# A change to a kernel

A Trainium2 kernel in raw Bass. Each change is traced through the code before it is run; then its result is given, and at the end why.

## The inputs

From the reference program:

~~~python
kernel_name = 'mk_flamingo_gated_d1_seqx_r4_baa6c3'
~~~

The reference program's inputs, by name, type and shape:

~~~text
x: float32 [64, 128, 256]
ctx_1024: float32 [64, 128, 256]
mask_BxS2_bf0: bool [64, 128]
g_xattn: float32 [1]
g_ffn: float32 [1]
L0_xattn_Wq: float32 [256, 1024]
L0_xattn_Wk: float32 [256, 1024]
L0_xattn_Wv: float32 [256, 1024]
L0_xattn_Wo: float32 [1024, 256]
L0_xattn_bo: float32 [256]
L0_ffn_w_gate: float32 [768, 256]
L0_ffn_w_up: float32 [768, 256]
L0_ffn_w_down: float32 [256, 768]
~~~

## The kernel

This version passes the check below. Parts that the changes do not touch are left out, as marked.

~~~python
from contextlib import ExitStack
import concourse.bass as bass
from concourse import mybir
ALU = mybir.AluOpType
ACT = mybir.ActivationFunctionType
F32 = mybir.dt.float32
F32R = mybir.dt.float32r
I16 = mybir.dt.int16
U16 = mybir.dt.uint16
U8 = mybir.dt.uint8
X = mybir.AxisListType.X
ABSMAX = bass.bass_isa.ReduceOp.absmax
P = 128
NB = 4
HD = 64
SCALE = HD ** -0.5
# ... lines 17 to 22 left out
def split(hi, lo):
    return [(hi, hi), (lo, hi), (hi, lo)]
def wait(eng, s, n):
    if not isinstance(n, int) or n > 0:
        eng.wait_ge(s, n)
def attention(nc, x, ctx, mask, g_xattn, wq, wk, wv, wo, bo, w_ffn, ident, x1_d, xn2_d, w_raw, amax_x):
    B, S, D = x.shape
# ... lines 30 to 35 left out
    T = NB * P
    VH = 512
    assert NC == 8 and INNER == 2 * VH
    YC = 3
    jobs = []
    for c in range(NC):
        jobs += [(c, "q", 0)]
        if c == NC - 1:
            jobs += [(c, "t", n) for n in range(KC)]
        jobs += [(c, "k", 0)]
        if c < 2:
            jobs += [(c, "v", 2 * c), (c, "v", 2 * c + 1)]
        elif c < 6:
            jobs += [(c, "v", NB + c - 2)]
        if c == YC:
            jobs += [(c, "y", 0), (c, "y", 1)]
    jobs += [(NC - 1, "t", n) for n in range(KC, 2 * KC)]
    NJ = len(jobs)
    FIRST = 2 * KC
    y_at = jobs.index((YC, "y", 0))
    last_k = jobs.index((NC - 1, "k", 0))
    assert NJ % 2 == 0 and FIRST % 2 == 0 and y_at % 2 == 0
    def first_job(n):
        return NJ - FIRST + n
    def jobs_of(c, kind):
        return [(i, n) for i, (cc, k, n) in enumerate(jobs) if cc == c and k == kind]
    def nth(g, i):
        if isinstance(g, int) and g == G:
            return i % 2, NJ // 2 * G - 1
        skipped = 0 if isinstance(g, int) and (g < 0 or (g == 0 and i < y_at)) else 1
        if isinstance(g, int) and g == G - 1 and i == last_k:
            skipped += KC // 2
        return i % 2, (FIRST + i) // 2 + (NJ // 2) * g - skipped
    with ExitStack() as st:
        def sb(name, shape, dt=F32):
            return st.enter_context(nc.sbuf_tensor(name, shape, dt))
        def sem(name):
            return st.enter_context(nc.semaphore(name))
        w_hi = [sb(f"w{n}_hi", [P, KC * INNER], F32R) for n in "qkvo"]
        w_lo = [sb(f"w{n}_lo", [P, KC * INNER], F32R) for n in "qkvo"]
        x_in = sb("x_in", [P, NB, D])
        ctx_in = sb("ctx_in", [P, NB, D])
        xn = sb("xn", [P, NB, D])
# ... lines 79 to 86 stand in the diff
        probT = sb("probT", [P, 2, NB, P])
        neg_max = sb("neg_max", [P, 2, NB])
        psums = sb("psums", [P, 2, NB])
        rsums = sb("rsums", [P, 2, NB])
        o_hi = sb("o_hi", [P, T], F32R)
        o_lo = sb("o_lo", [P, T], F32R)
        yT_sb = sb("yT_sb", [P, KC, T])
        mask_u8 = sb("mask_u8", [P, NB, P], U8)
        mask_add = sb("mask_add", [P, NB, P])
        causal = sb("causal", [P, P])
        x1 = sb("x1", [P, NB, D])
        xn2 = sb("xn2", [P, NB, D])
        bo_g = sb("bo_g", [P, D])
        tg = sb("tg", [P, 1])
        stats = sb("stats", [P, NB, 6])
        mean = sb("mean", [P, NB])
        stats2 = sb("stats2", [P, NB, 6])
        mean2 = sb("mean2", [P, NB])
        vare = sb("vare", [P, NB])
        vare2 = sb("vare2", [P, NB])
        m_sum, m_dif, v_sum, m_sq, v_eps = (sb(n, [P, NB]) for n in ("m_sum", "m_dif", "v_sum", "m_sq", "v_eps"))
        rstd = sb("rstd", [P, NB])
        rstd2 = sb("rstd2", [P, NB])
        mhalf = sb("mhalf", [P, NB])
        proj = [st.enter_context(nc.psum_tensor(f"proj{b}", [P, T], F32)) for b in range(2)]
        score = [st.enter_context(nc.psum_tensor(f"score{h}", [P, NB, P], F32)) for h in range(2)]
        trans = st.enter_context(nc.psum_tensor("trans", [P, NB, P], F32))
        pv = st.enter_context(nc.psum_tensor("pv", [P, NB, P], F32))
        yT = [st.enter_context(nc.psum_tensor(f"yT{n}", [P, T], F32)) for n in range(KC)]
        w_loaded = [sem(f"w{n}_loaded") for n in "qkvo"]
        w_high = sem("w_high")
        w_ready = sem("w_ready")
        small_loaded = sem("small_loaded")
        x_loaded = sem("x_loaded")
        ctx_loaded = sem("ctx_loaded")
        mask_loaded = sem("mask_loaded")
        ident_zero = sem("ident_zero")
        consts = sem("consts")
        gate_ready = sem("gate_ready")
        bo_ready = sem("bo_ready")
        stats_done = sem("stats_done")
        var_ready = sem("var_ready")
        rstd_ready = sem("rstd_ready")
        xn_ready = sem("xn_ready")
        xres_ready = sem("xres_ready")
        mask_ready = sem("mask_ready")
# ... lines 133 to 138 stand in the diff
        exp_done = sem("exp_done")
        recip_done = sem("recip_done")
        normed = sem("normed")
        transposed = sem("transposed")
        probT_copied = [sem(f"probT_copied{h}") for h in range(2)]
        pv_done = sem("pv_done")
        out_high = sem("out_high")
        out_split = sem("out_split")
        yT_copied = sem("yT_copied")
        wo_done = sem("wo_done")
        stats2_done = sem("stats2_done")
        var2_ready = sem("var2_ready")
        rstd2_ready = sem("rstd2_ready")
        xn2_ready = sem("xn2_ready")
        x1_stored = sem("x1_stored")
        xn2_stored = sem("xn2_stored")
        W1 = w_raw.shape[1] // 3
        NBLK = W1 // WBLOCK
        w_int = sb("w_int", [P, W1], I16)
        w_max = sb("w_max", [P, NBLK])
        w_scale = sb("w_scale", [P, NBLK])
        w_inv = sb("w_inv", [P, NBLK])
        ffn_loaded = sem("ffn_loaded")
        dequantised = sem("dequantised")
        def wait_x1(eng, g):
            if isinstance(g, int) and g == 0:
                return
            for i, n in jobs_of(YC, "y"):
                b, before = nth(g, i)
                eng.wait_ge(copied[b], before + 1)
        def drive(eng, step):
            for c in range(NC):
                step(0, c)
            with eng.Fori(1, G - 1) as i:
                for c in range(NC):
                    step(i, c)
            for c in range(NC):
                step(G - 1, c)
# ... lines 177 to 187 left out
        def _(sp):
# ... lines 189 to 192 left out
            def load_mask(g):
                rows = mask[bass.ds(g * NB, NB)].rearrange("(o b) k -> o b k", o=1)
                sp.dma_start(mask_u8[:], rows.broadcast_to([P, NB, P])).then_inc(mask_loaded, 16)
# ... lines 196 to 214 left out
            def load_next(g):
                sp.wait_ge(mask_ready, g + 1)
                sp.wait_ge(projected[1], nth(g, 1)[1])
# ... lines 218 to 224 left out
            for n, w in enumerate(w_ffn):
# ... lines 226 to 235 left out
        def _(gp):
# ... lines 237 to 251 left out
            def step(g, c):
                u, new, soft, old, more = parts(g, c)
                if soft:
                    for h in range(2):
                        gp.wait_ge(recip_done, 2 * (u - 1) + h + 1)
                        pr = prob[:, (c + 1) % 2, h]
                        gp.tensor_tensor(pr, pr, rsums[:, h, :].rearrange("p (b o) -> p b o", o=1).broadcast_to([P, NB, P]),
                                         ALU.mult).then_inc(normed, 1)
                if c == YC and new:
                    gp.wait_ge(x_loaded, 16 * (g + 1))
                    wait_x1(gp, g)
                    gp.tensor_tensor(xres[:], x_in[:], bo_g[:].rearrange("p (o n) -> p o n", o=1).broadcast_to([P, NB, D]),
                                     ALU.add).then_inc(xres_ready, 1)
                if c == YC + 1 and new and not (isinstance(g, int) and g == 0):
                    make_rstd2(g - 1)
                if c == 5 and new and more:
                    make_rstd(g + 1)
            make_rstd(0)
            gp.wait_ge(gate_ready, 1)
            gp.tensor_scalar(bo_g[:], bo_g[:], tg[:, 0:1], None, ALU.mult).then_inc(bo_ready, 1)
            gp.wait_ge(bo_ready, 1)
            drive(gp, step)
            make_rstd2(G - 1)
        @block.scalar
        def _(act):
            def w_high_part(n):
                act.wait_ge(w_loaded[n], 16)
                nc.scalar.activation(w_hi[n][:], w_stage(n), ACT.Copy).then_inc(w_high, 1)
            def high(g, i, n):
                b, before = nth(g, i)
                act.wait_ge(projected[b], before + 1)
                nc.scalar.activation(t_hi[n // KC][:, n % KC, :], proj[b][:], ACT.Copy).then_inc(high_done, 1)
            def exps(u, c, h):
                wait(act, transposed, 2 * (u - 2) + h + 1)
                act.wait_ge(max_done, 2 * u + h + 1)
                wait(act, normed, 2 * (u - 1) + h + 1)
                for b in range(NB):
                    nc.scalar.activation(prob[:, c % 2, h, b, :], masked[:, h, b, :], ACT.Exp,
                                         bias=neg_max[:, h, b:b + 1],
                                         accum_out=psums[:, h, b:b + 1]).then_inc(exp_done, 1)
            def step(g, c):
                u, new, soft, old, more = parts(g, c)
                if new:
                    (i, _), = jobs_of(c, "q")
# ... lines 296 to 302 stand in the diff
                    for i, n in ts[:KC]:
                        high(g, i, n)
                if old:
                    act.wait_ge(transposed, 2 * (u - 2) + 1)
                    wait(act, pv_done, u - 2)
                    nc.scalar.activation(probT[:, 0], trans[:], ACT.Copy).then_inc(probT_copied[0], 1)
                if c == 2 and not (isinstance(g, int) and g == 0):
                    copy_y(g - 1)
                if soft:
                    exps(u - 1, c + 1, 0)
                if new:
                    (i, _), = jobs_of(c, "k")
# ... lines 315 to 321 stand in the diff
                    exps(u - 1, c + 1, 1)
                if nxt:
                    high(g, *ts[KC + 1])
                if old:
                    act.wait_ge(pv_done, u - 1)
                    wait(act, wo_done, u - 2)
                    nc.scalar.activation(o_hi[:], pv[:], ACT.Copy).then_inc(out_high, 1)
            def copy_y(g):
                act.wait_ge(wo_done, NC * (g + 1))
                wait_x1(act, g)
                for k in range(KC):
                    nc.scalar.activation(yT_sb[:, k, :], yT[k][:], ACT.Copy).then_inc(yT_copied, 1)
            w_high_part(0)
            w_high_part(1)
            for n in range(2 * KC):
                high(-1, first_job(n), n)
            w_high_part(2)
            act.wait_ge(small_loaded, 32)
            nc.scalar.activation(tg[:], tg[:], ACT.Tanh).then_inc(gate_ready, 1)
            w_high_part(3)
            drive(act, step)
        @block.vector
        def _(dve):
            def w_low_part(n):
                dve.wait_ge(w_high, n + 1)
                nc.vector.tensor_tensor(w_lo[n][:], w_stage(n), w_hi[n][:].bitcast(F32), ALU.subtract).then_inc(w_ready, 1)
            MOMENTS = NB + 6
            def moments(stats, mean, var_eps, done, n, ready):
                v = nc.vector
                dve.wait_ge(done, n)
                v.tensor_tensor(m_sum[:], stats[:, :, 1], stats[:, :, 4], ALU.add).then_inc(done, 1)
                v.tensor_tensor(m_dif[:], stats[:, :, 1], stats[:, :, 4], ALU.subtract).then_inc(done, 1)
                v.tensor_tensor(v_sum[:], stats[:, :, 2], stats[:, :, 5], ALU.add).then_inc(done, 1)
                dve.wait_ge(done, n + 3)
                v.tensor_scalar(mean[:], m_sum[:], 0.5, None, ALU.mult).then_inc(done, 1)
                v.tensor_tensor(m_sq[:], m_dif[:], m_dif[:], ALU.mult).then_inc(done, 1)
                v.tensor_scalar(v_eps[:], v_sum[:], 1.0 / D, EPS, ALU.mult, ALU.add).then_inc(done, 1)
                dve.wait_ge(done, n + 6)
                v.scalar_tensor_tensor(var_eps[:], m_sq[:], 0.25, v_eps[:], ALU.mult, ALU.add).then_inc(ready, 1)
            def layernorm_stats(g):
                dve.wait_ge(x_loaded, 16 * (g + 1))
                for b in range(NB):
                    nc.vector.bn_stats(stats[:, b, :], x_in[:, b, :]).then_inc(stats_done, 1)
            def layernorm_moments(g):
                moments(stats, mean, vare, stats_done, MOMENTS * g + NB, var_ready)
            def normalise(g):
                dve.wait_ge(rstd_ready, g + 1)
                for b in range(NB):
                    last = nc.vector.tensor_scalar(xn[:, b, :], x_in[:, b, :], mean[:, b:b + 1], rstd[:, b:b + 1],
                                                   ALU.subtract, ALU.mult)
                last.then_inc(xn_ready, 1)
            def low(g, i, n, high_before):
                b, before = nth(g, i)
                dve.wait_ge(high_done, high_before + 1)
                nc.vector.tensor_tensor(t_lo[n // KC][:, n % KC, :], proj[b][:], t_hi[n // KC][:, n % KC, :].bitcast(F32),
                                        ALU.subtract).then_inc(copied[b], 1)
            def step(g, c):
                u, new, soft, old, more = parts(g, c)
                nxt = c == NC - 1 and new and more
                if soft:
                    for h in range(2):
                        n = 2 * (u - 1) + h + 1
                        dve.wait_ge(scored, n)
                        wait(dve, exp_done, NB * (n - 2))
                        nc.vector.tensor_tensor(masked[:, h], score[h][:], mask_add[:], ALU.add).then_inc(masked_done, 1)
                        dve.wait_ge(masked_done, n)
# ... lines 388 to 393 stand in the diff
                        dve.wait_ge(consts, 2)
                    nc.vector.scalar_tensor_tensor(mask_add[:], mask_u8[:], -FMAX,
                                                   causal[:].rearrange("p (o k) -> p o k", o=1).broadcast_to([P, NB, P]),
                                                   ALU.mult, ALU.min).then_inc(mask_ready, 1)
                    dve.wait_ge(mask_ready, g + 1)
                if old:
                    dve.wait_ge(transposed, 2 * (u - 2) + 2)
# ... lines 401 to 406 stand in the diff
                        cols = slice((n // NB) * VH, (n // NB + 1) * VH)
                        nc.vector.tensor_copy(v_sb[:, n % NB, cols], proj[b][:]).then_inc(copied[b], 1)
                if nxt:
                    low(g, *jobs_of(c, "t")[KC], 2 * KC * (g + 1) + KC)
                if c == 6 and new and more:
                    layernorm_moments(g + 1)
# ... lines 413 to 424 stand in the diff
                    dve.wait_ge(out_high, u - 1)
                    wait(dve, wo_done, u - 2)
                    nc.vector.tensor_tensor(o_lo[:], pv[:].rearrange("p b q -> p (b q)"), o_hi[:].bitcast(F32), ALU.subtract).then_inc(out_split, 1)
                if isinstance(g, int):
                    for work, n in beside.get((g, c), []):
                        work(n)
                if ys:
                    residual(g, 1)
                if c == YC + 1 and new and not (isinstance(g, int) and g == 0):
                    second_stats(g - 1)
                if c == 5 and new and more:
                    layernorm_stats(g + 1)
                if c == 6 and new and more:
                    normalise(g + 1)
                if c == YC + 3 and new and not (isinstance(g, int) and g == 0):
                    second_norm(g - 1)
                if c == NC - 1 and new and not (isinstance(g, int) and g == 0):
                    second_max(g - 1)
            def wide(a):
                return a[:].rearrange("p (a o) -> p a o", o=1).broadcast_to([P, NBLK, WBLOCK])
            def blocks(n):
                return w_raw[:, n * W1:(n + 1) * W1].rearrange("p (a b) -> p a b", b=WBLOCK)
            ints = w_int[:].rearrange("p (a b) -> p a b", b=WBLOCK)
            def weight_scales(n):
                dve.wait_ge(ffn_loaded, 48)
                wait(dve, dequantised, 5 * n)
                nc.vector.tensor_reduce(w_max[:], blocks(n), X, ALU.max, apply_absolute_value=True).then_inc(dequantised, 1)
                dve.wait_ge(dequantised, 5 * n + 1)
                nc.vector.tensor_scalar(w_scale[:], w_max[:], 1.0 / WQMAX, TINY, ALU.mult, ALU.max).then_inc(dequantised, 1)
                dve.wait_ge(dequantised, 5 * n + 2)
                nc.vector.reciprocal(w_inv[:], w_scale[:]).then_inc(dequantised, 1)
            def weight_ints(n):
                dve.wait_ge(dequantised, 5 * n + 3)
                nc.vector.tensor_tensor(ints, blocks(n), wide(w_inv), ALU.mult).then_inc(dequantised, 1)
            def weight_values(n):
                dve.wait_ge(dequantised, 5 * n + 4)
                nc.vector.tensor_tensor(blocks(n), ints, wide(w_scale), ALU.mult).then_inc(dequantised, 1)
# ... lines 462 to 464 left out
            def residual(g, n):
                dve.wait_ge(xres_ready, g)
                wait(dve, x1_stored, 16 * (g - 1))
                i, _ = jobs_of(YC, "y")[n]
                b, before = nth(g, i)
                dve.wait_ge(projected[b], before + 1)
                rows = slice(n * NB // 2, (n + 1) * NB // 2)
                nc.vector.scalar_tensor_tensor(x1[:, rows], proj[b][:].rearrange("p (b d) -> p b d", d=D), tg[:, 0:1],
                                               xres[:, rows], ALU.mult, ALU.add).then_inc(copied[b], 1)
# ... lines 474 to 478 left out
            def second_norm(g):
                dve.wait_ge(rstd2_ready, g + 1)
                wait(dve, xn2_stored, 16 * g)
                for b in range(NB):
                    nc.vector.tensor_scalar(xn2[:, b, :], x1[:, b, :], mean2[:, b:b + 1], rstd2[:, b:b + 1],
                                            ALU.subtract, ALU.mult).then_inc(xn2_ready, 1)
# ... lines 485 to 504 left out
        def _(pe):
            pe.wait_ge(consts, 1)
            def product(b, before, stat, mov, n=KC):
                wait(pe, copied[b], before)
                passes = [(k, s, m) for k in range(n) for s, m in split(0, 1)]
                for j, (k, s, m) in enumerate(passes):
                    last = nc.tensor.matmul(proj[b][:], stat(s, k), mov(m, k), start=(j == 0), stop=(j == len(passes) - 1))
                last.then_inc(projected[b], 1)
            def weights_left(g, c, i, n):
                b, before = nth(g, i)
                w, t = (w_hi[n], w_lo[n]), (t_hi[n], t_lo[n])
                product(b, before, lambda s, k: w[s][:, k * INNER + c * P:k * INNER + (c + 1) * P], lambda m, k: t[m][:, k, :])
            def value(g, i, n):
                b, before = nth(g, i)
                e, half = n % NB, n // NB
                t, w = (t_hi[1], t_lo[1]), (w_hi[2], w_lo[2])
                product(b, before, lambda s, k: t[s][:, k, e * P:(e + 1) * P],
                        lambda m, k: w[m][:, k * INNER + half * VH:k * INNER + (half + 1) * VH])
            def transpose_in(g, i, n):
                b, before = nth(g, i)
                if n == 0:
                    pe.wait_ge(xn_ready, g + 2)
                if n == KC:
                    pe.wait_ge(ctx_loaded, 16 * (g + 2))
                wait(pe, copied[b], before)
                src = (xn, ctx_in)[n // KC]
                for e in range(NB):
                    last = nc.tensor.transpose(proj[b][:, e * P:(e + 1) * P], src[:, e, (n % KC) * P:(n % KC + 1) * P], ident[:])
                last.then_inc(projected[b], 1)
            def transpose_prob(u, c, h):
                pe.wait_ge(normed, 2 * u + h + 1)
                wait(pe, probT_copied[1 - h], u + h)
                for b in range(NB):
                    last = nc.tensor.transpose(trans[:, b, :], prob[:, c % 2, h, b, :], ident[:])
                last.then_inc(transposed, 1)
            def times_v(u, c):
                for h in range(2):
                    pe.wait_ge(probT_copied[h], u + 1)
                wait(pe, out_split, u)
                for b in range(NB):
                    for h in range(2):
                        last = nc.tensor.matmul(pv[h * HD:(h + 1) * HD, b, :], v_sb[:, b, c * P + h * HD:c * P + (h + 1) * HD],
                                                probT[:, h, b, :], start=True, stop=True)
                last.then_inc(pv_done, 1)
            def scores(g, c, u):
                for kind in "qk":
                    (i, _), = jobs_of(c, kind)
                    b, before = nth(g, i)
                    pe.wait_ge(copied[b], before + 1)
# ... lines 554 to 565 stand in the diff
                for k in range(KC):
                    for j, (s, m) in enumerate(split(0, 1)):
                        at = c * D + k * P
                        last = nc.tensor.matmul(yT[k][:], w[s][:, at:at + P], o[m][:], start=(c == 0 and j == 0),
                                                stop=(c == NC - 1 and j == 2), skip_group_check=True)
                last.then_inc(wo_done, 1)
            def transpose_y(g, i, n):
                b, before = nth(g, i)
                pe.wait_ge(yT_copied, KC * g)
                wait(pe, copied[b], before)
                for e in range(2):
                    for k in range(KC):
                        last = nc.tensor.transpose(proj[b][:, (e * KC + k) * P:(e * KC + k + 1) * P],
                                                   yT_sb[:, k, (2 * n + e) * P:(2 * n + e + 1) * P], ident[:])
                last.then_inc(projected[b], 1)
            def step(g, c):
                u, new, soft, old, more = parts(g, c)
                co = (c - 2) % NC
                nxt = c == NC - 1 and new and more
                ts = jobs_of(c, "t")
                first = isinstance(g, int) and g == 0 and c == 0
                oldest = not isinstance(g, int) or 3 <= u < U + 3
                if first:
                    pe.wait_ge(w_ready, 1)
                if new:
                    weights_left(g, c, jobs_of(c, "q")[0][0], 0)
                if nxt:
                    transpose_in(g, *ts[0])
                if oldest and c != NC - 2:
                    if isinstance(g, int) and u == 3:
                        pe.wait_ge(w_ready, 4)
                    if c == 3:
                        wait(pe, yT_copied, KC * g)
                    out_product(u - 3, (c - 3) % NC)
                if nxt:
                    transpose_in(g, *ts[1])
                if old:
                    transpose_prob(u - 2, co, 0)
                if first:
                    pe.wait_ge(w_ready, 2)
                if new:
                    weights_left(g, c, jobs_of(c, "k")[0][0], 1)
# ... lines 608 to 615 left out
                if new:
                    for i, n in jobs_of(c, "v"):
                        value(g, i, n)
                ys = jobs_of(c, "y") if new and not (isinstance(g, int) and g == 0) else []
# ... lines 620 to 627 left out
                if new:
# ... lines 629 to 632 left out
            for i, n in jobs_of(YC, "y"):
# ... lines 634 to 650 left out
def product(nc, bank, stat, mov, KC):
    passes = [(k, s, m) for k in range(KC) for s, m in split(0, 1)]
    for j, (k, s, m) in enumerate(passes):
        last = nc.tensor.matmul(bank, stat(s, k), mov(m, k), start=(j == 0), stop=(j == len(passes) - 1))
    return last
def gate_products(nc, w_raw, ident, xn2_d, n_x_d, gate_d, wup, wd, n_x, xT, stage, amax_x, ext_gate, s_x, G):
    I, KC = wup[0].shape[2], wup[0].shape[1]
    D = KC * P
    IC, T = I // P, NB * P
    RING = IC
    W1 = IC * D
    with ExitStack() as st:
        def sb(name, shape, dt=F32):
            return st.enter_context(nc.sbuf_tensor(name, shape, dt))
        def sem(name):
            return st.enter_context(nc.semaphore(name))
# ... lines 667 to 671 left out
        ring = [st.enter_context(nc.psum_tensor(f"ring{n}", [P, T], F32)) for n in range(RING)]
        tr = [st.enter_context(nc.psum_tensor(f"tr{k}", [P, T], F32)) for k in range(KC)]
# ... lines 674 to 699 left out
        def _(sp):
# ... lines 701 to 724 left out
        def _(gp):
# ... lines 726 to 728 left out
        def _(act):
            for n in range(len(w_jobs)):
                act.wait_ge(w_transposed, n + 1)
                to, bank = weights(n, 0)
                nc.scalar.activation(to, bank, ACT.Copy).then_inc(w_high, 1)
            def quantise_x(t, b):
                wait(act, n_x_stored[b], 8 * (t - b))
                wait(act, x_ready, KC * (t - 1))
                for k in range(KC):
                    act.wait_ge(x_transposed, KC * t + k + 1)
                    nc.scalar.activation(n_x[:, b, k, :], tr[k][:], ACT.Copy, scale=inv_x[:, 0:1]).then_inc(x_int, 1)
                wait(act, product_done, IC * (t - 1))
                for k in range(KC):
                    act.wait_ge(x_int, KC * t + k + 1)
                    nc.scalar.activation(xT[b][0][:, k, :], n_x[:, b, k, :], ACT.Copy).then_inc(x_high, 1)
            def step(t, b, last):
                if not last:
                    quantise_x(t + 1, 1 - b)
                for n in range(IC):
# ... lines 748 to 751 left out
                    nc.scalar.activation(stage[b][:, n * T:(n + 1) * T], ring[n][:], ACT.Copy).then_inc(staged, 1)
# ... lines 753 to 756 left out
        def _(dve):
# ... lines 758 to 760 left out
            v.tensor_scalar(s_x[:], a2[:], 1.0 / QMAX, TINY, ALU.mult, ALU.max).then_inc(scale_step, 1)
            dve.wait_ge(scale_step, 1)
            v.reciprocal(inv_x[:], s_x[:]).then_inc(scale_step, 1)
            dve.wait_ge(scale_step, 2)
            for n in range(len(w_jobs)):
                dve.wait_ge(w_high, n + 1)
                to, bank = weights(n, 1)
                v.tensor_tensor(to, bank, weights(n, 0)[0].bitcast(F32), ALU.subtract).then_inc(w_copied, 1)
            def low(t, b):
                wait(dve, product_done, IC * (t - 1))
                for k in range(KC):
                    dve.wait_ge(x_high, KC * t + k + 1)
                    v.tensor_tensor(xT[b][1][:, k, :], n_x[:, b, k, :], xT[b][0][:, k, :].bitcast(F32), ALU.subtract).then_inc(x_ready, 1)
            def extremes(t, b, h):
                dve.wait_ge(staged, IC * t + (h + 1) * HI)
                for e, op in enumerate((ALU.max, ALU.min)):
                    v.tensor_reduce(ext_gate[:, e, bass.ds(2 * t + h, 1)], stage[b][:, h * HI * T:(h + 1) * HI * T],
# ... lines 778 to 786 left out
        def _(pe):
            for n, (kind, m, k, h) in enumerate(w_jobs):
# ... lines 789 to 816 left out
def gate_scales(nc, gate_d, last_gate, ext_gate, s_x, s_g, k_g, k_p, s_p, G, N):
    with ExitStack() as st:
        def sb(name, shape, dt=F32):
            return st.enter_context(nc.sbuf_tensor(name, shape, dt))
        def sem(name):
            return st.enter_context(nc.semaphore(name))
# ... lines 823 to 839 left out
        with ExitStack() as st1:
            block = st1.enter_context(nc.Block())
            @block.gpsimd
            def _(gp):
# ... lines 844 to 846 left out
            def _(act):
                act.wait_ge(step_done, 7)
                nc.scalar.activation(sig_top[:], n_top[:], ACT.Sigmoid, scale=s_g[:, 0:1]).then_inc(top_sig, 1)
            @block.vector
            def _(dve):
# ... lines 852 to 861 left out
                chain(v.tensor_scalar(a4[:], a3[:], s_x[:, 0:1], 1.0 / QMAX, ALU.mult, ALU.mult))
                chain(v.tensor_scalar(s_g[:], a4[:], TINY, None, ALU.max))
                chain(v.reciprocal(inv_g[:], s_g[:]))
                chain(v.tensor_scalar(k_g[:], inv_g[:], s_x[:, 0:1], None, ALU.mult))
                chain(v.tensor_scalar(unit_p[:], s_g[:], 1.0 / 65536.0, None, ALU.mult))
                chain(v.tensor_scalar(n_top[:], a2[:, 0:1], k_g[:, 0:1], None, ALU.mult))
                dve.wait_ge(top_sig, 1)
                chain(v.tensor_scalar(n_sig_top[:], sig_top[:], 65536.0, 65535.0, ALU.mult, ALU.min))
                chain(v.tensor_tensor(p_top[:], n_top[:], n_sig_top[:], ALU.mult))
                chain(v.tensor_scalar(silu_top[:], p_top[:], unit_p[:, 0:1], None, ALU.mult))
                v.tensor_scalar(slow[:], silu_top[:], NEGATIVE_SILU, None, ALU.is_lt).then_inc(slow_known, 1)
        with ExitStack() as st2:
# ... lines 874 to 880 left out
            loaded, rounded, sig_done, sig_int, prod_done, reduced, am_local, am_all = (
                st2.enter_context(nc.semaphore(n)) for n in
# ... lines 883 to 887 left out
            def _(sp):
# ... lines 889 to 896 left out
            def _(gp):
# ... lines 898 to 902 left out
            def _(act):
                act.wait_ge(slow_known, 1)
                with if_slow(act):
                    with act.Fori(0, G) as t:
                        act.wait_ge(loaded, 16 * t + 16)
                        nc.scalar.activation(n_g[:], gate[:], ACT.Copy, scale=k_g[:, 0:1]).then_inc(rounded, 1)
                        act.wait_ge(rounded, t + 1)
                        nc.scalar.activation(sig[:], n_g[:], ACT.Sigmoid, scale=s_g[:, 0:1]).then_inc(sig_done, 1)
            @block.vector
            def _(dve):
                v = nc.vector
                dve.wait_ge(slow_known, 1)
                with if_slow(dve):
                    v.memset(prod[:], 0.0).then_inc(prod_done, 1)
                    with dve.Fori(0, G) as t:
                        dve.wait_ge(sig_done, t + 1)
                        v.tensor_scalar(n_s[:], sig[:], 65536.0, 65535.0, ALU.mult, ALU.min).then_inc(sig_int, 1)
                        dve.wait_ge(sig_int, t + 1)
                        v.tensor_tensor(prod[:], n_g[:], n_s[:], ALU.mult).then_inc(prod_done, 1)
# ... lines 922 to 931 left out
                chain(v.tensor_scalar(a3[:], p_top[:], unit_p[:, 0:1], 1.0 / QMAX, ALU.mult, ALU.mult))
                chain(v.tensor_scalar(s_p[:], a3[:], TINY, None, ALU.max))
                chain(v.reciprocal(a4[:], s_p[:]))
                chain(v.tensor_scalar(k_p[:], a4[:], unit_p[:, 0:1], None, ALU.mult))
PAIRS = 3
def up_product(nc, pe, pair, wup, xT, reads, done):
    KC, T = wup[0].shape[1], NB * P
    for i in range(PAIRS):
        reads(i)
        for e in range(2):
            n = 2 * i + e
            last = product(nc, pair[i][:, e * T:(e + 1) * T], lambda s, k: wup[s][:, k, n * P:(n + 1) * P],
# ... lines 944 to 949 left out
def up_products(nc, n_x_d, gate_d, wup, n_x, xT, x_wide, gate, sig, stage, n_p, ahead, amax_up, s_g, k_g, k_p, G, IC):
    T = NB * P
    KC = wup[0].shape[1]
    H = IC * T // 2
    PN = 2 * T
    assert IC == 2 * PAIRS
    with ExitStack() as st:
        def sb(name, shape, dt=F32):
            return st.enter_context(nc.sbuf_tensor(name, shape, dt))
        def sem(name):
            return st.enter_context(nc.semaphore(name))
# ... lines 961 to 979 left out
        def _(sp):
# ... lines 981 to 1000 left out
        def _(gp):
            def step(t, b, last):
# ... lines 1003 to 1005 left out
                for k in range(KC):
                    gp.wait_ge(x_high, KC * (t - 1) + k + 1)
                    gp.tensor_tensor(xT[1 - b][1][:, k, :], x_wide[:, k, :], xT[1 - b][0][:, k, :].bitcast(F32), ALU.subtract).then_inc(x_ready, 1)
            two_buffers(gp, G, step)
            gp.wait_ge(ahead.widened, 1)
            for k in range(KC):
                gp.wait_ge(ahead.high, k + 1)
                gp.tensor_tensor(xT[1][1][:, k, :], x_wide[:, k, :], xT[1][0][:, k, :].bitcast(F32), ALU.subtract).then_inc(ahead.ready, 1)
        @block.scalar
        def _(act):
            def high(t, b):
                act.wait_ge(x_loaded[b], 8 * t + 8 * b)
                wait(act, x_ready, KC * (t - 1))
                nc.scalar.activation(x_wide[:], n_x[:, 1 - b], ACT.Copy).then_inc(x_widened, 1)
                wait(act, product_done, PAIRS * (t - 1))
                for k in range(KC):
                    nc.scalar.activation(xT[1 - b][0][:, k, :], n_x[:, 1 - b, k, :], ACT.Copy).then_inc(x_high, 1)
            def round_gate(t, h):
                wait(act, gate_loaded[h], 16 * t)
                wait(act, silu_int[h], t)
                nc.scalar.activation(n_g[:, h], gate[:, h], ACT.Copy, scale=k_g[:, 0:1]).then_inc(rounded[h], 1)
            def sigmoid(t, h):
                act.wait_ge(rounded[h], t + 1)
                wait(act, sig_int[h], t)
                nc.scalar.activation(sig[:, h], n_g[:, h], ACT.Sigmoid, scale=s_g[:, 0:1]).then_inc(sig_done[h], 1)
            def step(t, b, last):
# ... lines 1032 to 1036 left out
                else:
                    act.wait_ge(ahead.loaded[0], 16)
                    act.wait_ge(x_ready, KC * (G - 1))
                    nc.scalar.activation(x_wide[:], n_x[:, 1], ACT.Copy).then_inc(ahead.widened, 1)
                    act.wait_ge(product_done, PAIRS * (G - 1))
                    for k in range(KC):
                        nc.scalar.activation(xT[1][0][:, k, :], n_x[:, 1, k, :], ACT.Copy).then_inc(ahead.high, 1)
                if kept(t):
                    for i in range(PAIRS):
                        act.wait_ge(product_done, PAIRS * t + i + 1)
                        nc.scalar.activation(stage[b][:, i * PN:(i + 1) * PN], pair[i][:], ACT.Copy).then_inc(staged, 1)
            two_buffers(act, G, step)
        @block.vector
        def _(dve):
            v = nc.vector
            def silu(t, h):
                dve.wait_ge(sig_done[h], t + 1)
                wait(dve, silu_int[h], t)
                v.tensor_scalar(n_s[:, h], sig[:, h], 65536.0, 65535.0, ALU.mult, ALU.min).then_inc(sig_int[h], 1)
                dve.wait_ge(sig_int[h], t + 1)
                v.scalar_tensor_tensor(n_p[:, bass.ds(t, 1), h * H:(h + 1) * H].rearrange("p o n -> p (o n)"), n_g[:, h], k_p[:, 0:1],
                                       n_s[:, h], ALU.mult, ALU.mult).then_inc(silu_int[h], 1)
# ... lines 1059 to 1074 left out
        def _(pe):
# ... lines 1076 to 1079 left out
def hidden_max(nc, n_x_d, n_u_d, wup, n_x, xT, x_wide, up, n_u, hid, n_p, ahead, prefetch, amax_up, amax_hid, s_x, s_p, s_hid, G, N):
    KC, T = wup[0].shape[1], NB * P
    PN = 2 * T
    x_loaded, x_widened, x_high, x_ready = ahead.loaded, ahead.widened, ahead.high, ahead.ready
    with ExitStack() as st:
        def sb(name, shape, dt=F32):
            return st.enter_context(nc.sbuf_tensor(name, shape, dt))
        def sem(name):
            return st.enter_context(nc.semaphore(name))
# ... lines 1089 to 1109 left out
        def _(sp):
# ... lines 1111 to 1131 left out
        def _(gp):
            gp.wait_ge(amax_local, 1)
            gp.partition_all_reduce(a2[:], a1[:], P, ABSMAX).then_inc(amax_all, 1)
            def step(t, b, last):
# ... lines 1136 to 1138 left out
                for k in range(KC):
                    gp.wait_ge(x_high, KC * (t - 2) + k + 1)
                    gp.tensor_tensor(xT[1 - b][1][:, k, :], x_wide[:, k, :], xT[1 - b][0][:, k, :].bitcast(F32), ALU.subtract).then_inc(x_ready, 1)
            skip_two(gp, G, step)
        @block.scalar
        def _(act):
            def high(t, b):
                act.wait_ge(x_loaded[b], 8 * (t - b))
                wait(act, x_ready, KC * (t - 2))
                nc.scalar.activation(x_wide[:], n_x[:, 1 - b], ACT.Copy).then_inc(x_widened, 1)
                wait(act, product_done, PAIRS * (t - 3))
                for k in range(KC):
                    nc.scalar.activation(xT[1 - b][0][:, k, :], n_x[:, 1 - b, k, :], ACT.Copy).then_inc(x_high, 1)
            def step(t, b, last):
                wait(act, stored[b], 8 * (t - b))
                wait(act, hid_done, PAIRS * (t - 1))
                for i in range(PAIRS):
                    part = slice(i * PN, (i + 1) * PN)
# ... lines 1157 to 1161 left out
                    nc.scalar.activation(n_u[:, b, part], source, ACT.Copy, scale=k_u[:, 0:1]).then_inc(up_int, 1)
# ... lines 1163 to 1167 left out
        def _(dve):
# ... lines 1169 to 1171 left out
            v.tensor_scalar(a3[:], a2[:], s_x[:, 0:1], 1.0 / QMAX, ALU.mult, ALU.mult).then_inc(scale_step, 1)
# ... lines 1173 to 1175 left out
            v.reciprocal(r_u[:], s_u[:]).then_inc(scale_step, 1)
            dve.wait_ge(scale_step, 3)
            v.tensor_scalar(k_u[:], r_u[:], s_x[:, 0:1], None, ALU.mult).then_inc(scale_step, 1)
            v.tensor_tensor(s_hid[:], s_p[:], s_u[:], ALU.mult).then_inc(scale_step, 1)
            def step(t, b, last):
                def part(i):
                    return slice(i * PN, (i + 1) * PN)
                def times(i):
# ... lines 1184 to 1186 left out
                    v.tensor_tensor(hid[:, part(i)], n_p[:, bass.ds(slot(t), 1), part(i)].rearrange("p o n -> p (o n)"),
                                    n_u[:, b, part(i)], ALU.mult).then_inc(hid_done, 1)
# ... lines 1189 to 1200 left out
        def _(pe):
# ... lines 1202 to 1218 left out
def down_products(nc, loads, g_ffn, ident, n_h, yT_sb, res, n_p, wd, out, amax_hid, s_hid, G, IC):
    D = wd[0].shape[1] // IC
    KC, T = D // P, NB * P
    HJ = IC // 2
    H = HJ * T
    n_u, x1, n_u_loaded, x1_loaded, load, load_x1 = loads
    with ExitStack() as st:
        def sb(name, shape, dt=F32):
            return st.enter_context(nc.sbuf_tensor(name, shape, dt))
        def sem(name):
            return st.enter_context(nc.semaphore(name))
# ... lines 1230 to 1239 left out
        yT = [[st.enter_context(nc.psum_tensor(f"yT5{b}{k}", [P, T], F32)) for k in range(KC)] for b in range(2)]
# ... lines 1241 to 1256 left out
        def _(sp):
# ... lines 1258 to 1280 left out
        def _(gp):
# ... lines 1282 to 1284 left out
        def _(act):
            act.wait_ge(tg_loaded, 16)
            nc.scalar.activation(tg[:], tg[:], ACT.Tanh).then_inc(tg_ready, 1)
            def high(t, h):
                act.wait_ge(rounded, 2 * t + h + 1)
                wait(act, half_done, 2 * (t - 1) + h + 1)
                nc.scalar.activation(h_hi[:, h], n_h[:, h], ACT.Copy).then_inc(high_done, 1)
            def copy_y(t, b):
                act.wait_ge(half_done, 2 * t + 2)
                wait(act, transposed, t)
                for k in range(KC):
                    nc.scalar.activation(yT_sb[:, k, :], yT[b][k][:], ACT.Copy).then_inc(yT_copied, 1)
# ... lines 1297 to 1306 left out
        def _(dve):
# ... lines 1308 to 1310 left out
            v.tensor_scalar(a3[:], a2[:], s_hid[:, 0:1], 1.0 / QMAX, ALU.mult, ALU.mult).then_inc(scale_step, 1)
# ... lines 1312 to 1314 left out
            v.reciprocal(r_o[:], s_o[:]).then_inc(scale_step, 1)
            dve.wait_ge(scale_step, 3)
            v.tensor_scalar(k_o[:], r_o[:], s_hid[:, 0:1], None, ALU.mult).then_inc(scale_step, 1)
            dve.wait_ge(scale_step, 4)
            def quantise(t, b, h):
# ... lines 1320 to 1322 left out
                v.scalar_tensor_tensor(n_h[:, h], n_p[:, bass.ds(t, 1), h * H:(h + 1) * H].rearrange("p o n -> p (o n)"), k_o[:, 0:1],
                                       n_u[b][:, h * H:(h + 1) * H], ALU.mult, ALU.mult).then_inc(rounded, 1)
            def low(t, h):
                dve.wait_ge(high_done, 2 * t + h + 1)
                v.tensor_tensor(h_lo[:, h], n_h[:, h], h_hi[:, h].bitcast(F32), ALU.subtract).then_inc(low_done, 1)
            def result(t, b):
# ... lines 1329 to 1331 left out
                for h in range(2):
                    rows = slice(h * NB // 2, (h + 1) * NB // 2)
                    last_op = v.scalar_tensor_tensor(res[b][:, rows], y[b][:, rows], y_scale[:, 0:1], x1[b][:, rows], ALU.mult, ALU.add)
# ... lines 1335 to 1349 left out
            v.tensor_tensor(y_scale[:], s_o[:], tg[:], ALU.mult).then_inc(scale_step, 1)
# ... lines 1351 to 1354 left out
        def _(pe):
            def half(t, b, h):
# ... lines 1357 to 1360 left out
                for k in range(KC):
                    for j in range(HJ):
                        for n, (w, m) in enumerate(split(0, 1)):
                            at = (h * HJ + j) * D + k * P
                            last = nc.tensor.matmul(yT[b][k][:], wd[w][:, at:at + P], parts[m][:, h, j * T:(j + 1) * T],
# ... lines 1366 to 1382 left out
def program(nc, x, ctx, mask, g_xattn, g_ffn, wq, wk, wv, wo, bo, w_gate, w_up, w_down, out):
    B, S, D = x.shape
    I = w_up.shape[0]
    G, IC, KC, T = B // NB, I // P, D // P, NB * P
    N = IC * T
# ... lines 1388 to 1392 left out
    n_x_d = dram("n_x_d", (P, G, D // P, T), I16)
    gate_d = dram("gate_d", (P, G, N))
    n_u_d = dram("n_u_d", (P, G, IC * T), I16)
    with ExitStack() as st:
        def sb(name, shape, dt=F32):
            return st.enter_context(nc.sbuf_tensor(name, shape, dt))
# ... lines 1399 to 1408 left out
        with ExitStack() as st1:
            def sb1(name, shape, dt=F32, side="left"):
                return st1.enter_context(nc.sbuf_tensor(name, shape, dt, side=side))
            wup = [sb1(f"wup_{n}", [P, KC, I], F32R) for n in ("hi", "lo")]
            n_x = sb1("n_x", [P, 2, KC, T], I16)
            xT = [[sb1(f"xT{n}{b}", [P, KC, T], F32R) for n in ("hi", "lo")] for b in range(2)]
# ... lines 1415 to 1418 left out
            x_wide = w_raw[:, N:N + KC * T].rearrange("p (k n) -> p k n", k=KC)
# ... lines 1420 to 1433 left out
        yT_sb = w_raw[:, 0:KC * T].rearrange("p (k n) -> p k n", k=KC)
# ... lines 1435 to 1453 left out
~~~

## The check

Each version is built for the chip and then run in the instruction-level simulator with its race detector on. The run must end, and the outputs must be finite and agree with the reference within bounds. A version can fail by a data race, a semaphore race, a deadlock, NaN or inf, wrong values, a read of memory that it has not written, or a refusal by the build. The simulator fills memory that was never written with NaN and refuses most reads of bytes that still belong to an earlier tile.

## Change 1, to the kernel above

~~~diff
--- before.py
+++ after.py
@@ -79,8 +79,7 @@
         xres = sb("xres", [P, NB, D])
         t_hi = [sb(f"t{n}_hi", [P, KC, T], F32R) for n in "xc"]
         t_lo = [sb(f"t{n}_lo", [P, KC, T], F32R) for n in "xc"]
-        qT = sb("qT", [P, T])
-        kT = sb("kT", [P, T])
+        q_hi, q_lo, k_hi, k_lo = (sb(n, [P, T], F32R) for n in ("q_hi", "q_lo", "k_hi", "k_lo"))
         v_sb = sb("v_sb", [P, NB, INNER])
         masked = sb("masked", [P, 2, NB, P])
         prob = sb("prob", [P, 2, 2, NB, P])
@@ -133,6 +132,7 @@
         projected = [sem(f"projected{b}") for b in range(2)]
         copied = [sem(f"copied{b}") for b in range(2)]
         high_done = sem("high_done")
+        qk_high = sem("qk_high")
         scored = sem("scored")
         masked_done = sem("masked_done")
         max_done = sem("max_done")
@@ -296,7 +296,7 @@
                     b, before = nth(g, i)
                     act.wait_ge(projected[b], before + 1)
                     wait(act, scored, 2 * u)
-                    nc.scalar.activation(qT[:], proj[b][:], ACT.Copy, scale=SCALE).then_inc(copied[b], 1)
+                    nc.scalar.activation(q_hi[:], proj[b][:], ACT.Copy, scale=SCALE).then_inc(qk_high, 1)
                 nxt = c == NC - 1 and new and more
                 ts = jobs_of(c, "t")
                 if nxt:
@@ -315,7 +315,7 @@
                     b, before = nth(g, i)
                     act.wait_ge(projected[b], before + 1)
                     wait(act, scored, 2 * u)
-                    nc.scalar.activation(kT[:], proj[b][:], ACT.Copy).then_inc(copied[b], 1)
+                    nc.scalar.activation(k_hi[:], proj[b][:], ACT.Copy).then_inc(qk_high, 1)
                 if nxt:
                     high(g, *ts[KC])
                 if soft:
@@ -388,6 +388,11 @@
                         nc.vector.tensor_reduce(neg_max[:, h, :], masked[:, h], X, ALU.max, negate=True).then_inc(max_done, 1)
                         if nxt:
                             low(g, *jobs_of(c, "t")[h], 2 * KC * (g + 1) + h)
+                if new:
+                    (i, _), = jobs_of(c, "q")
+                    b, _ = nth(g, i)
+                    dve.wait_ge(qk_high, 2 * u + 1)
+                    nc.vector.scalar_tensor_tensor(q_lo[:], proj[b][:], SCALE, q_hi[:].bitcast(F32), ALU.mult, ALU.subtract).then_inc(copied[b], 1)
                 if c == 0 and new:
                     dve.wait_ge(mask_loaded, 16 * (g + 1))
                     if isinstance(g, int) and g == 0:
@@ -401,6 +406,11 @@
                     wait(dve, pv_done, u - 2)
                     nc.vector.tensor_copy(probT[:, 1], trans[:]).then_inc(probT_copied[1], 1)
                 if new:
+                    (i, _), = jobs_of(c, "k")
+                    b, _ = nth(g, i)
+                    dve.wait_ge(qk_high, 2 * u + 2)
+                    nc.vector.tensor_tensor(k_lo[:], proj[b][:], k_hi[:].bitcast(F32), ALU.subtract).then_inc(copied[b], 1)
+                if new:
                     for i, n in jobs_of(c, "v"):
                         b, before = nth(g, i)
                         dve.wait_ge(projected[b], before + 1)
@@ -413,12 +423,14 @@
                 ys = c == YC and new and not (isinstance(g, int) and g == 0)
                 if ys:
                     residual(g, 0)
+                def reciprocals(h):
+                    n = 2 * (u - 1) + h + 1
+                    dve.wait_ge(exp_done, NB * n)
+                    wait(dve, normed, n - 2)
+                    nc.vector.reciprocal(rsums[:, h, :], psums[:, h, :]).then_inc(recip_done, 1)
                 if soft:
-                    for h in range(2):
-                        n = 2 * (u - 1) + h + 1
-                        dve.wait_ge(exp_done, NB * n)
-                        wait(dve, normed, n - 2)
-                        nc.vector.reciprocal(rsums[:, h, :], psums[:, h, :]).then_inc(recip_done, 1)
+                    reciprocals(0)
+                    reciprocals(1)
                 if nxt:
                     low(g, *jobs_of(c, "t")[KC + 1], 2 * KC * (g + 1) + KC + 1)
                 if old:
@@ -554,12 +566,14 @@
                 for h in range(2):
                     wait(pe, masked_done, 2 * (u - 1) + h + 1)
                 rows = [slice(h * HD, (h + 1) * HD) for h in range(2)]
+                q, k = (q_hi, q_lo), (k_hi, k_lo)
                 for b in range(NB):
-                    for h in range(2):
-                        last = nc.tensor.matmul(score[h][:, b, :], qT[rows[h], b * P:(b + 1) * P], kT[rows[h], b * P:(b + 1) * P],
-                                                start=True, stop=True)
-                        if b == NB - 1:
-                            last.then_inc(scored, 1)
+                    cols = slice(b * P, (b + 1) * P)
+                    for n, (sp, mp) in enumerate(split(0, 1)):
+                        for h in range(2):
+                            last = nc.tensor.matmul(score[h][:, b, :], q[sp][rows[h], cols], k[mp][rows[h], cols], start=(n == 0), stop=(n == 2))
+                            if b == NB - 1 and n == 2:
+                                last.then_inc(scored, 1)
             def out_product(u, c):
                 pe.wait_ge(out_split, u + 1)
                 w, o = (w_hi[3], w_lo[3]), (o_hi, o_lo)
~~~

### Trace

1. The hunks, in order.
   - Hunk 1 drops `qT` and `kT` ([P, T] float32) and adds `q_hi, q_lo, k_hi, k_lo` ([P, T] F32R).
   - Hunk 2 adds semaphore `qk_high`.
   - Hunk 3 (scalar, "q" job) writes `q_hi` and increments `qk_high`, no longer `copied[b]`.
   - Hunk 4 (scalar, "k" job) does the same with `k_hi`.
   - Hunk 5 (vector) adds the `q_lo` operation after the `if soft:` loop, reading `proj[b]` and incrementing `copied[b]`.
   - Hunk 6 (vector) adds the `k_lo` operation after the `probT` copy, also incrementing `copied[b]`.
   - Hunk 7 puts the reciprocals into a local function called for h = 0 and 1, with the same waits.
   - Hunk 8 (tensor) turns each score product into three passes over `split(0, 1)` into `score[h][:, b, :]`, with `scored` on the last pass.

2. Space and operands. [P, 512] at 4 bytes is 2 KiB per partition. Two tensors become four, so growth is 4 KiB. Declarations are partly left out, so the total cannot be formed. `q_lo` takes one PSUM input (`proj[b]`) and one SBUF input, and the Trainium skill allows a VectorE instruction at most one tensor input from PSUM. Both SBUF operands start at partition 0. The `bitcast(F32)` read has the form used for `t_lo`, and the writes go to SBUF. No illegal operand is visible.

3. Do the score passes accumulate properly? For each b the order is n = 0, 1, 2, with h alternating inside. `score[0]` and `score[1]` are separate 2 KiB tensors of [P, 4, 128], one bank each. Within a bank, group b closes at n = 2 before group b+1 sets `start`. A later `start` clears bits over the bank but not data, so completed columns stand. The pass list is (hi,hi), (lo,hi), (hi,lo), and `scored` rises once per h at b = 3, n = 2. Counts remain two per step.

4. Can the new SBUF tensors be overwritten while PE reads them? Scalar waits `wait(act, scored, 2 * u)` before `q_hi` and before `k_hi`, so the previous step's score matmuls are complete. Vector waits `qk_high` at 2u+1 and 2u+2, each met only by Scalar's increments, which follow that wait. `scores` then waits `copied[b]` at `before + 1` for both kinds, and that increment now comes from Vector after Scalar's. The chain covers all four tensors.

5. The moved increment on `copied[b]` needs its consumers traced. First the job numbers.
   - `proj[b][:, (e * KC + k) * P:...]` with e below 2 filling T = 512 columns indicates KC = 2, agreeing with `jobs_of(c, "t")[h]` for h in 0, 1.
   - Column 0 holds jobs 0–3, column 1 holds 4–7, column 2 holds 8–10.
   - Column 3 holds q 11, k 12, v 13, y 14 and 15.
   - Column 4 holds 16–18, column 5 holds 19–21, column 6 holds 22–23.
   - Column 7 holds q 24, t0 25, t1 26, k 27, t2 28, t3 29.
   - So NJ = 30, FIRST = 4, y_at = 14, which meets the printed assertions on evenness.

6. The first trips, u = 0 and a middle column. At u = 0 Vector has no soft work, so it waits `qk_high` at 1, which Scalar gives after `projected`. Then `q_lo` frees the bank. `k_lo` waits 2, and PE reaches the k job independently of Vector's later work. At a middle step, say u = 4, Scalar writes `q_hi`, later runs `exps(3, 5, 0)`, then writes `k_hi`. The exps wait `max_done` at 7, which Vector gives in its soft loop ahead of `q_lo`. The `normed` count it needs, 2·2+1 = 5, comes from reciprocals in step 3. No cycle appears between `k_lo` and the reciprocals of the same step.

7. Column 7 differs, because the soft loop contains more than masking. For g = 0, c = 7, u = 7, with a following group, `nxt` is true. Inside `for h in range(2)` stands `low(g, *jobs_of(c, "t")[h], 2 * KC * (g + 1) + h)`. Question: can both `low` calls finish before `q_lo`, which stands after the whole loop?

8. PE in that step issues q (job 24), then `transpose_in(g, *ts[0])`, then the output product where applicable, then `transpose_in(g, *ts[1])`. For job 24, `nth(0, 24)` gives bank 0 and before = 28/2 − 1 = 13. For t0, job 25, the bank is 1, so it does not depend on q. For t1, job 26, the bank is 0 and before = 30/2 − 1 = 14. Check of the count on `copied[0]`: two preamble jobs, plus twelve even jobs 0–22 less the skipped y at 14, make 13. The fourteenth increment is exactly q's. Hence `wait(pe, copied[b], before)` for t1 is met only after `q_lo`.

9. Vector in that step. Iteration h = 0 ends with `low` of t0, which waits `high_done` at 5. Four preamble highs plus t0 give 5, and t0 can be reached. Iteration h = 1 ends with `low` of t1, which waits `dve.wait_ge(high_done, high_before + 1)` with high_before = 2·2·1 + 1 = 5, hence 6. The sixth increment is Scalar's `high` of t1, which first does `act.wait_ge(projected[b], before + 1)`, that is `projected[0]` at 15. That increment is on the last transpose of t1, held by PE for `copied[0]` at 14.

10. The cycle closes. Vector cannot reach `q_lo` until `high_done` is 6; Scalar cannot give 6 until t1 is projected; PE cannot project t1 until `copied[0]` is 14; only `q_lo` makes it 14. Before the change the fourteenth increment was Scalar's own `qT` copy, issued before its `high` calls, so Vector was not in the loop. No other increment can stand in: the later bank-0 copies, such as t1's own `low`, lie behind the same wait. Whatever the left-out lines of `scores` placement do, a PE that stops earlier would also not free bank 0.

11. Does anything excuse this step? `parts` is left out, but u = 7 has a predecessor, so `soft` follows from its use, and `drive` always runs `step(0, 7)` and then `step(G - 1, c)`, so with two or more groups `more` holds at g = 0. The remaining hunks were closed above, and hunk 7 alters no wait.

12. Weighing. Steps 2 to 4 leave no race or refusal on the printed lines; the space total stays unknown. The stop in step 10 depends on no timing: each engine's program order together with exact counts forces it in the first group's last column, before any later result can be compared. The forecast is a hang, with Vector, Scalar and PE each waiting on the next.

Verdict before the run: it deadlocks (chance of passing: 3 in 100).

### Result

The version deadlocked.

~~~text
DeadlockException: Deadlock detected!
simulate(): machine quiescent with 18 timeline(s) still parked — deadlock:
  Core 0: PE waits for DVE, DVE waits for ACT, ACT waits for PE.
  The program has branches, so an instruction said to be still to come may never run.
  Core 0: PE is stuck at I-2792 (Matmult, kernel.py:544): copied0 (Sem122) is 13 and must be >= 14. DVE I-1371 (TensorTensor, kernel.py:376) would
~~~

## Trying a fix

Step 10 of the trace found this fault: PE's `copied0` at 13, needing 14, is the count of step 8, and the message's PE, DVE and ACT ring is that cycle. The text is cut after "would". The repair must put `q_lo` before the `low` of t1.

~~~diff
--- before.py
+++ after.py
@@ -387,6 +387,4 @@
                         dve.wait_ge(masked_done, n)
                         nc.vector.tensor_reduce(neg_max[:, h, :], masked[:, h], X, ALU.max, negate=True).then_inc(max_done, 1)
-                        if nxt:
-                            low(g, *jobs_of(c, "t")[h], 2 * KC * (g + 1) + h)
                 if new:
                     (i, _), = jobs_of(c, "q")
@@ -394,4 +392,7 @@
                     dve.wait_ge(qk_high, 2 * u + 1)
                     nc.vector.scalar_tensor_tensor(q_lo[:], proj[b][:], SCALE, q_hi[:].bitcast(F32), ALU.mult, ALU.subtract).then_inc(copied[b], 1)
+                if nxt:
+                    for h in range(2):
+                        low(g, *jobs_of(c, "t")[h], 2 * KC * (g + 1) + h)
                 if c == 0 and new:
                     dve.wait_ge(mask_loaded, 16 * (g + 1))
~~~

`q_lo` now waits only for the masking loop and `q_hi`, so `copied[0]` reaches 14 before Vector asks for t1's high part. Both `low` calls keep their order and counts, and no space is added. The remaining risk is `k_lo`: it stands behind the `transposed` wait, while t3 needs its bank. If the left-out PE lines put t3 before the second `transpose_prob`, another ring shows. Columns 2 to 6 already pass that wait, so success is likely. Chance of passing: 83 in 100.

The patched version passed the check.

The run confirms that `q_lo` ahead of both `low` calls frees the bank; the patched version was not run on a chip. This cures the fault and keeps the whole change. It gives up the place of t0's `low` between the two maskings: that call now follows the h = 1 reduction and `q_lo`. The forecast's ring over t3 rested on left-out PE lines and did not appear.

## Why change 1 failed

An increment that frees a bank has to be reachable without any wait that depends on the bank's next user. The rule follows from the code's exact counts and in-order engines: the Trainium skill calls the VectorE and ScalarE queues strict FIFO and keeps matmuls in program order, so a chip would hang too (not run). Before the change Scalar's `qT` copy freed the bank, ahead of its `high` calls.

The trace in hindsight. The forecast of a hang is the outcome reported, with the same cause. Steps 8 to 10 decided it and hold: the fourteenth increment of `copied[0]` belongs to job 24, t1 waits for it, and `low` for t1 stood ahead of `q_lo`. Step 11 inferred `soft` from its use and `more` from `drive`, since `parts` is left out, and step 2 left the space total open. The failing run reached this wait, so the program was built and its allocations fitted. The patched version passed with the score passes and the `k_lo` lines unaltered, so no second fault showed in them under this check.

To carry over. When a bank-freeing increment moves from one engine to another, check where it now stands in that engine's order: any earlier wait there that depends on the next user of the same bank closes a cycle. Run the irregular column, here the last one with its extra `low` calls, with real counts.
